# A change to a kernel

A Trainium2 kernel in raw Bass. Each change is traced through the code before it is run; then its result is given, and at the end why.

## The inputs

From the reference program:

~~~python
kernel_name = 'mk_sandwich_d1_jaxref_r4_f5bb2b'
~~~

The reference program's inputs, by name, type and shape:

~~~text
L0_attn_x: float32 [8, 512, 256]
L0_attn_Wqk_t: float32 [256, 256]
L0_attn_Wv_t: float32 [256, 256]
L0_attn_Wo_t: float32 [256, 256]
L0_attn_tau_t: float32 [16, 1, 1]
L0_attn_Wqk_c: float32 [256, 256]
L0_attn_Wv_c: float32 [256, 256]
L0_attn_Wo_c: float32 [256, 256]
L0_attn_tau_c: float32 [8, 1, 1]
L0_attn_ln1_w: float32 [256]
L0_attn_ln1_b: float32 [256]
L0_attn_ln2_w: float32 [256]
L0_attn_ln2_b: float32 [256]
L0_attn_gamma1: float32 [256]
L0_attn_gamma2: float32 [256]
L0_ffn_w_router: float32 [256, 8]
L0_ffn_w1: float32 [8, 256, 1024]
L0_ffn_b1: float32 [8, 1024]
L0_ffn_w2: float32 [8, 1024, 256]
L0_ffn_b2: float32 [8, 256]
~~~

## The kernel

This version passes the check below. Parts that the changes do not touch are left out, as marked.

~~~python
import collections
import math
import struct
from contextlib import ExitStack
import numpy as np
import concourse.bass as bass
from concourse import mybir
B, N, D = 8, 512, 256
H, DH = 16, 16
CH, CDH = 8, 32
NE, HID = 8, 1024
EPS = 1e-5
# ... lines 13 to 111 left out
def at_least(eng, sem, value):
    if not isinstance(value, int) or value > 0:
# ... lines 114 to 126 left out
    def wait(self, spare=None):
# ... lines 128 to 130 left out
def program(nc, x, weights, vecs, consts, experts1, experts2, out):
# ... lines 132 to 140 left out
    with outer:
# ... lines 142 to 219 left out
        SQ = sb("SQ", [P, KC, N], f32)
# ... lines 221 to 241 left out
        qf_ready, sq_ready, qp_ready, np_ready = sem("qf_ready"), sem("sq_ready"), sem("qp_ready"), sem("np_ready")
# ... lines 243 to 286 left out
        def others_emptied(pe, b):
            if isinstance(b, int) and b + BEHIND >= B:
                pe.wait_ge(pre_free, PRE_USES * B)
            else:
                pe.wait_ge(pre_free, PRE_USES * (b + BEHIND) + 5)
        def late_bank(b):
            return PB[:, 0, :] if isinstance(b, int) and b >= B - 2 else PA[:, :]
        def bank(b, j):
            if isinstance(b, int) and b == 0 and j in (1, 2):
                return PB[:, j - 1, :]
            return PA[:, :]
        def sync_program(sp):
            xv = x.rearrange("(b p c) e -> b p c e", p=P, c=C)
            sp.dma_start(X[:, 0:C, :], xv[0]).then_inc(x_loaded, 16)
            sp.dma_start(VV[:, :], vecs).then_inc(v_loaded, 16)
            sp.dma_start(KT[:, :], consts).then_inc(v_loaded, 16)
            wview = weights.rearrange("p (w k n) -> p w k n", w=6, k=KC)
            sp.dma_start(WA[:, :, :, :], wview[:, 0:2]).then_inc(w_loaded, 16)
            sp.dma_start(WB[:, 1:4, :, :], wview[:, 3:6]).then_inc(w_rest, 16)
            for h in range(H // KC):
                q, g = h % 4, h // 4
                at = 32 * q + DH * g
                sp.dma_start(WB[at:at + DH, 0, :, :], wview[DH * h:DH * h + DH, 2]).then_inc(w_rest, 16)
            for b in range(1, B):
                sp.dma_start(X[:, C * b:C * b + C, :], xv[b]).then_inc(x_rest, 16)
            sp.wait_ge(setup_pool, 5)
            def store(b, m):
                wait_alone(sp, qp_ready, KC * b + m + 1, alone)
                for g in (2 * m, 2 * m + 1):
                    at_least(sp, op_loaded[g], LOADS * b)
                for k in range(3):
                    sp.dma_start(qs[m][k].rearrange("d h n -> h d n"), QP[:, m, k, :]).then_inc(q_stored[m], 16)
            def store_norms(b):
                wait_alone(sp, np_ready, b + 1, alone)
                for g in range(GROUPS):
                    at_least(sp, op_loaded[g], LOADS * b)
                sp.dma_start(ns.rearrange("x h n -> h x n"), NP[:, :, :]).then_inc(n_stored, 16)
            def load(b, m):
                wait_alone(sp, q_stored[m], PARTS * (b + 1), alone)
                at_least(sp, s_full, UNITS * b - UNITS // 2 * (1 - m))
                for g in (2 * m, 2 * m + 1):
                    if not (isinstance(b, int) and b == 0 and g == 0):
                        load_keys(sp, b, g)
                        load_queries(sp, b, g)
            def clear(b):
                sp.dma_start(rows.rearrange("(e b p r) f -> b p e (r f)", e=NE, b=B, p=P)[ds(b, 1)]
                             .rearrange("a p e f -> (a p) e f"),
                             ZERO[:, :].unsqueeze(1).to_broadcast([P, NE, C * ROW])).then_inc(rows_clear, 16)
            def att(b, par, pos, first):
                if pos == 0:
                    load(b, 1)
                if pos == 9:
                    clear(b)
                if isinstance(b, int) and b == B - 2 and pos == 4:
                    sp.dma_start(ys.rearrange("(p n r) e -> p n (r e)", p=P, r=C),
                                 ZERO[:, 0:C * D].unsqueeze(1).to_broadcast([P, TOK // P // C + DUMPS // C, C * D])).then_inc(choices_clear, 16)
            do = {"att": att}
            def sq(b, par):
                store(b, 0)
                store_norms(b)
                if isinstance(b, int) and b == 0:
                    sp.wait_ge(q_stored[0], PARTS)
                    load_queries(sp, b, 0)
                store(b, 1)
                load(b, 0)
            do["sq"] = sq
            return do
        def gpsimd_program(pool):
            g = nc.gpsimd
            two_ones = struct.unpack("<f", struct.pack("<I", 0x3F803F80))[0]
            pool.sem_inc(rows_free, 1)
            g.memset(HALF[:, :, :], -0.5).then_inc(half_ready, 1)
            pool.wait_ge(half_ready, 1)
            g.memset(OPA[6 * DH:KA, :, :].bitcast(f32), two_ones).then_inc(setup_pool, 1)
            pool.wait_ge(setup_pool, 1)
            g.memset(AT[:, :, :], 0.0).then_inc(setup_pool, 1)
            g.memset(ZERO[:, :], 0.0).then_inc(setup_pool, 1)
            g.memset(COUNT[:, :, :], 0.0).then_inc(setup_pool, 1)
            def rest_of_setup():
                pool.wait_ge(z1_ready, 1)
                pool.wait_ge(setup_pool, 4)
                g.memset(OPB[6 * DH:KA, :, :].bitcast(f32), two_ones).then_inc(setup_pool, 1)
                pool.wait_ge(setup_pool, 5)
# ... lines 370 to 375 stand in the diff
            do["qk0"], do["qk1"] = qk(0), qk(1)
            def residual(b, par):
                mus, rss = SM2[:, 4, :], SM2[:, 5, :]
                pool.wait_ge(rs_ready, b + 1)
                at_least(pool, x1_ready, 4 * b)
                g.tensor_copy(mus, MU[:, ds(C * b, C)]).then_inc(x1_links, 1)
                g.tensor_copy(rss, RS[:, ds(C * b, C)]).then_inc(x1_links, 1)
                pool.wait_ge(x1_links, 3 * b + 2)
                g.tensor_tensor(mus, mus, rss, ALU.mult).then_inc(x1_links, 1)
            do["residual"] = residual
            def prefix(b, par):
                pool.wait_ge(rows_clear, 16 * (b + 1))
                wait_alone(pool, slot_ready, b + 1, alone)
                for c in range(C):
                    for k in range(2):
                        g.indirect_dma_start(out=rows, out_offset=IND(ap=SLOT[:, k, c:c + 1], axis=0),
                                             in_=PAY[:, c, :], in_offset=None).then_inc(sent, 16)
                pool.wait_ge(sent, 16 * 2 * C * (b + 1))
                pool.sem_inc(rows_free, 1)
            do["prefix"] = prefix
            def norm1(b, par):
                if isinstance(b, int) and b == 0:
                    pool.wait_ge(setup_pool, 4)
                pool.wait_ge(var1_ready, b + 1)
                g.tensor_tensor(SM[:, 3, :, :], SM[:, 0, :, :], HALF[:, 0:2, :], ALU.pow).then_inc(root1_ready, 1)
                if isinstance(b, int) and b == 0:
                    rest_of_setup()
            do["norm1"] = norm1
            def proj(b, par):
                pool.wait_ge(var2_ready, b + 1)
                g.tensor_tensor(SM2[:, 3, :], SM2[:, 0, :], HALF[:, 0, :], ALU.pow).then_inc(root2_ready, 1)
            do["proj"] = proj
            def end_root(b, n):
                pool.wait_ge(var3_ready, 2 * b + n + 1)
                g.tensor_tensor(SM2[:, 2, :], SM2[:, 1, :], HALF[:, 0, :], ALU.pow).then_inc(root3_ready, 1)
            def chan(b, par):
                end_root(b, 0)
            do["chan"] = chan
            def chan_stats(b, par):
                end_root(b, 1)
            do["chan_stats"] = chan_stats
            return do
        def scalar_program(act):
            a = nc.scalar
            act.wait_ge(half_ready, 1)
            a.activation(WARM[:, :], HALF[:, 0, :], ACT.Exp)
            for half in range(2):
                a.activation(VA[:, half, :, :, :].rearrange("p c h d -> p (c h d)"), HALF[:, 0, 0:1].to_broadcast([P, C * H * 32]),
                             ACT.Copy, scale=-2.0).then_inc(ones_ready, 1)
            act.wait_ge(v_loaded, 32)
            do = {}
            def take(b, j):
                act.wait_ge(pre_full, PRE_USES * b + j + 1)
            def takep(b, j):
                act.wait_ge(post_full, POST_USES * b + j + 1)
                return PB[:, j % 2, :]
            def affine(dst, src, w, bias):
                return a.activation(dst, src, ACT.Identity, scale=w, bias=bias)
            def xt(k):
                def step(b, par):
                    take(b, k)
                    affine(XT[:, k, :], bank(b, k), vec("ln1_w")[:, k:k + 1], vec("ln1_b")[:, k:k + 1]).then_inc(pre_free, 1)
                return step
            do["xt0"], do["xt1"] = xt(0), xt(1)
            def qk(m):
                def step(b, par):
                    take(b, 2 + m)
                    at_least(act, sq_ready, KC * b)
# ... lines 444 to 449 stand in the diff
            def residual(b, par):
                at_least(act, x1_added, b)
                act.wait_ge(x1_links, 3 * b + 3)
                for c in range(C):
                    a.activation(X1[:, c, :], X[:, ds(C * b + c, 1), :].rearrange("p a e -> p (a e)"), ACT.Identity,
                                 scale=SM2[:, 5, c:c + 1], bias=SM2[:, 4, c:c + 1]).then_inc(x1_ready, 1)
            do["residual_rows"] = residual
            def vv(i):
                def step(b, par):
                    take(b, 5 + i)
                    at_least(act, pv_done, SETS * (b - 1))
                    if isinstance(b, int) and b == 0:
# ... lines 462 to 468 stand in the diff
            do["v0"], do["v1"] = vv(0), vv(1)
            def x2t(b, par):
                for k in range(KC):
                    affine(X2T[:, k, :], takep(b, 2 + k), vec("ln2_w")[:, k:k + 1], vec("ln2_b")[:, k:k + 1]
                           ).then_inc(post_free[k], 1)
            do["x2t"] = x2t
            def qkc(b, par):
                for i in range(2):
                    a.copy(QC[:, 2 * i:2 * i + 2, :], takep(b, 4 + i).rearrange("p (c e) -> p c e", c=2)
                           ).then_inc(post_free[i], 1)
            do["qkc"] = qkc
            def mixc(b, par):
                a.copy(MB[:, :, :], takep(b, 8).rearrange("p (k e) -> p k e", k=2)).then_inc(post_free[0], 1)
            do["mix"] = mixc
            def weff(b, par):
                a.copy(WE[:, :, :], takep(b, 9).rearrange("p (k e) -> p k e", k=2)).then_inc(post_free[1], 1)
            do["weff"] = weff
            def z3t(k):
                def step(b, par):
                    act.wait_ge(late_full, LATE_USES * b + k + 1)
                    a.copy(Z3T[:, k, :], late_bank(b)).then_inc(late_free, 1)
                return step
            do["z3t0"], do["z3t1"] = z3t(0), z3t(1)
            def att(b, par, pos, first):
                s = pos // 2
                if first and pos == 0:
                    act.wait_ge(setup_done, 1)
                if pos % 2 == 0:
                    at_least(act, pv_done, SETS * b + s - 1)
                for i in range(2):
                    h = 2 * (pos % 2) + i
                    u = 4 * s + h
                    act.wait_ge(s_full, UNITS * b + u + 1)
                    a.activation(E[:, s % 2, h, :, :], PS[:, u % 2, :, :], ACT.Exp,
                                 scale=vec("tau_t")[:, 4 * (s // 2) + h:4 * (s // 2) + h + 1]).then_inc(e_ready, 1)
            do["att"] = att
            def evacuate(b, g):
                act.wait_ge(pv_done, SETS * b + 2 * g + 2)
                if g == 0:
                    at_least(act, otn_ready, KC * b)
                a.copy(OT[:, g, :], PO[:, :]).then_inc(po_read, 1)
            def att_end(b, par, pos, first):
                if pos % 4 == 1:
                    if pos > 1:
                        evacuate(b, pos // 4 - 1)
                    elif not first:
                        evacuate(b - 1, GROUPS - 1)
            do["att_end"] = att_end
            do["drain1"] = lambda b, par: evacuate(b, GROUPS - 1)
            def soft_c(b, par):
                act.wait_ge(l_ready, b + 1)
                for k in range(2):
                    a.activation(LX[:, k, :], L[:, k, :], ACT.Exp, bias=LS[:, 1, k:k + 1],
                                 accum_out=LS[:, 2, k:k + 1]).then_inc(lx_ready, 1)
            do["soft_c"] = soft_c
            def soft(b, par):
                act.wait_ge(lg_ready, b + 1)
                a.activation(PR[:, :, :], LG[:, :, :], ACT.Exp).then_inc(pr_ready, 1)
            do["soft"] = soft
            return do
        def vector_program(dve):
            v = nc.vector
            post.eng = ends.eng = late.eng = dve
            for i in range(2):
                dve.sem_inc(post_free[i], 1)
            def scales():
                dve.wait_ge(v_loaded, 32)
                dve.wait_ge(w_rest, 16 * (1 + H // KC))
                v.tensor_scalar_mul(vec("tau_t"), vec("tau_t"), 2.0 / math.sqrt(DH))
                v.tensor_scalar_mul(vec("tau_c"), vec("tau_c"), 2.0 / math.sqrt(N))
                for k in range(KC):
                    v.tensor_tensor(mat(wo, k), mat(wo, k), vec("gamma1"), ALU.mult)
                    last = v.tensor_tensor(mat(woc, k), mat(woc, k), vec("gamma2"), ALU.mult)
                last.then_inc(setup_done, 1)
                dve.wait_ge(setup_done, 1)
                dve.wait_ge(setup_pool, 5)
            early = Chain(dve, early_links, 2 * C + 2)
            pre = Chain(dve, pre_links, 2 * KC + 3)
            def take(b, j):
                dve.wait_ge(pre_full, PRE_USES * b + j + 1)
# ... lines 549 to 554 left out
            def norm1(b, par):
                early.at(b)
                if isinstance(b, int) and b == 0:
                    dve.wait_ge(x_loaded, 16)
                if isinstance(b, int) and b == 1:
# ... lines 560 to 573 left out
            def z1(b, par):
# ... lines 575 to 582 left out
                if isinstance(b, int) and b == 0:
# ... lines 584 to 776 left out
            def begin(b, par):
                if isinstance(b, int) and b == B - 3:
# ... lines 779 to 786 left out
        def tensor_program(pe):
# ... lines 788 to 792 left out
            def give(b, j):
                if isinstance(b, int) and b == 0 and j < 4:
# ... lines 795 to 799 left out
                return bank(b, j)
            def give_late(b, j):
                if j == 0:
                    others_emptied(pe, b)
                    if isinstance(b, int) and b == B - 2:
# ... lines 805 to 857 left out
            def qk(m):
                def step(b, par):
                    ps = give(b, 2 + m)
                    if isinstance(b, int) and b == 0:
# ... lines 862 to 867 left out
            def sq(b, par):
                ps = give(b, 4)
                for m in range(KC):
                    pe.wait_ge(sq_ready, KC * b + m + 1)
                    i = t.matmul(ps[0:H, :], const("indicator")[:, H * m:H * m + H], SQ[:, m, :], start=(m == 0), stop=(m == KC - 1))
# ... lines 873 to 894 left out
            def proj(b, par):
                if isinstance(b, int) and b == 0:
# ... lines 897 to 900 left out
            def x2t(b, par):
                pe.wait_ge(z2_ready, b + 1)
                if isinstance(b, int) and b == B - 1:
# ... lines 904 to 1081 left out
    S, at = LEFT, [0]
# ... lines 1083 to 1168 left out
def stage2(nc, made, tables, tables_ready, const, rows, ys, experts1, experts2, begun, PB, X, out):
# ... lines 1170 to 1255 left out
    def gpsimd(pool, do):
# ... lines 1257 to 1299 left out
        def begin(b, par):
            if isinstance(b, int) and b == B - 3:
# ... lines 1302 to 1692 left out
~~~

## The check

Each version is built for the chip and then run in the instruction-level simulator with its race detector on. The run must end, and the outputs must be finite and agree with the reference within bounds. A version can fail by a data race, a semaphore race, a deadlock, NaN or inf, wrong values, a read of memory that it has not written, or a refusal by the build. The simulator fills memory that was never written with NaN and refuses most reads of bytes that still belong to an earlier tile.

## Change 1, to the kernel above

~~~diff
--- before.py
+++ after.py
@@ -370,6 +370,8 @@
             do = {}
             def qk(m):
                 def step(b, par):
+                    if isinstance(b, int) and b == 0 and m == 1:
+                        return
                     pool.wait_ge(qf_ready, KC * b + m + 1)
                     g.tensor_tensor(SQ[:, m, :], QF[:, m, :], QF[:, m, :], ALU.mult).then_inc(sq_ready, 1)
                 return step
@@ -444,6 +446,9 @@
                     at_least(act, qp_ready, KC * b)
                     at_least(act, q_stored[m], PARTS * b)
                     a.copy(QF[:, m, :], bank(b, 2 + m)).then_inc(qf_ready, 1)
+                    if isinstance(b, int) and b == 0 and m == 1:
+                        act.wait_ge(sq_ready, 1)
+                        a.activation(SQ[:, m, :], bank(b, 2 + m), ACT.Square).then_inc(sq_ready, 1)
                     a.copy(QP[:, m, 0, :], bank(b, 2 + m)).then_inc(pre_free, 1)
                 return step
             do["qk0"], do["qk1"] = qk(0), qk(1)
@@ -462,7 +467,7 @@
                         act.wait_ge(ones_ready, 2)
                     a.copy(VA[:, par, 2 * i:2 * i + 2, :, 0:DH],
                            PA[:, :].rearrange("p (c h d) -> p c h d", c=2, h=H)).then_inc(pre_free, 1)
-                    if isinstance(b, int) and b == 0 and i == 1:
+                    if isinstance(b, int) and b == 0 and i == 0:
                         act.wait_ge(q_stored[0], PARTS)
                         load_keys(act, b, 0)
                 return step
~~~

### Trace

1. The diff, hunk by hunk.
 - Hunk 1, Pool `qk`: for b = 0, m = 1 the step returns early, dropping `wait_ge(qf_ready, 2)` and the multiply into `SQ[:, 1, :]` with its `sq_ready` increment.
 - Hunk 2, ScalarE `qk`: for b = 0, m = 1, between the copy to `QF` and the copy to `QP`, it adds a wait `sq_ready >= 1` and a `Square` from `bank(0, 3)` into `SQ[:, 1, :]`, incrementing `sq_ready`.
 - Hunk 3, ScalarE `vv`: the wait on `q_stored[0]` and `load_keys(act, 0, 0)` move from i = 1 to i = 0.

2. Count of `sq_ready`. Before: Pool adds 1 per (b, m), so block b ends at 2b + 2. After: block 0 has Pool's 1 for m = 0 and ScalarE's 1 for m = 1, total 2. Block 1 continues with Pool's 3 and 4; block 7 ends at 16. TensorE's `pe.wait_ge(sq_ready, KC * b + m + 1)` keeps its values.

3. Could the two incrementers be mixed up? ScalarE waits `sq_ready >= 1` before its Square, and only Pool's m = 0 multiply can supply that. Value 2 needs ScalarE's increment. Value 3 comes from Pool at b = 1, m = 0, after `qf_ready >= 3`. That increment is ScalarE's copy at b = 1, m = 0, behind `at_least(act, sq_ready, 2)`, which needs the Square complete. Every value has one source, in a chained order.

4. Does the dropped Pool wait `qf_ready >= 2` carry anything else? Pool's next wait on that semaphore is `qf_ready >= 3`, which implies it. Its m = 0 multiply at b = 1 writes `SQ[:, 0, :]`, read by TensorE's block 0 `sq` matmul. In the passing code the printed chain through ScalarE's take orders that: `take(1, 2)` needs `pre_full >= PRE_USES + 3`, later in TensorE's in-order matmuls than block 0's use 4. For `SQ[:, 1, :]` at b = 1 Pool writes after `qf_ready >= 4`, behind the same take. The write after ScalarE's Square is ordered by step 3.

5. The Square's operands. `bank(0, 3)`: j = 3 is not in (1, 2), so it is `PA[:, :]`, a PSUM bank of fp32. `SQ` is `[P, KC, N]` f32 in SBUF; `SQ[:, 1, :]` is `[P, 512]`, the shape copied to `QF`. ScalarE reads PSUM and writes SBUF legally. Square has the cheap 1 ULP budget in the Trainium skill's ScalarE page, so squaring raw PSUM instead of `QF` differs at most by QF's rounding, toward the exact value. A table load, if any, is inserted by the compiler.

6. Is PA still held during the Square? `take(0, 3)` waits `pre_full >= 4`, and the release is `pre_free` on the later `QP` copy, same engine. ScalarE's queue is strict FIFO, but completion of the Square before the release matters: the copy issues after it and reads the same bank, and increments on an in-order engine fire after the earlier read. TensorE cannot overwrite PA before that.

7. Does the ScalarE wait deadlock? Pool's m = 0 step needs `qf_ready >= 1`, from ScalarE's `qk0` copy. Pool's predecessors: `norm1` at b = 0, then `rest_of_setup`, needing `z1_ready >= 1`, which VectorE produces before TensorE's transposes and hence before `QF` exists. `qk0` completes on ScalarE without Pool for b = 0. So the wait ends, provided Pool's order has `qk0` before anything depending on `QP` of m = 1; the list order is left out, but Pool formerly ran `qk0` before `qk1` too.

8. Hunk 3. In `vv(0)` ScalarE now waits `q_stored[0] >= PARTS` before `vv(1)`. Who raises it? SP's `store(0, 0)` waits `qp_ready >= 1` and issues three stores of `QP[:, 0]`. `PARTS` includes the three, and no printed line adds ScalarE-side stores. SP then does `store_norms(0)`, which waits `np_ready >= 1`, but after `store(0, 0)`. Does `qp_ready >= 1` need ScalarE's `v1`? `QP` parts 1 and 2 are made by VectorE from `QP[:, 0, 0]`, after `qk0`'s `pre_free`, in lines left out.

9. Could VectorE's block 0 work stand behind something that needs use 6 of `pre`? Its `pre` chain lies around uses 2 to 4 (q, squares, norms), with `v0` and `v1` being uses 5 and 6. The release of use 5, `pre_free` on the `VA` copy, precedes the new wait, so TensorE can go on to use 6 even while ScalarE stands there. Only use 6's copy and later ScalarE work are delayed; nothing printed makes `QP` of m = 0 depend on them.

10. Are the keys' reads ordered? `load_keys(act, 0, 0)` follows the same wait on `q_stored[0]`, so the DRAM source is written. Its destination OPA was memset by Pool (`setup_pool` 1); the printed act code waits for neither in the old or new place. OPA rows `6 * DH:KA` are set there, and the key rows are presumably below. The memset precedes `norm1` on Pool, which precedes z1 and hence `q_stored[0]`. The move by one `v` step loses only the wait `take(0, 6)`, whose chain does not guard OPA in block 0.

11. Weighing. The riskiest access is the Square of PA into `SQ[:, 1, :]`; it is closed by `take`, by the later `pre_free`, and by `at_least(act, sq_ready, KC * b)`. The residual risk is the unseen VectorE order behind the earlier `q_stored` wait. The forecast is that it passes.

Verdict before the run: it passes the check (chance of passing: 77 in 100).

### Result

The version passed the check. It also gave the right result on a Trainium2 chip.

## Why change 1 passed

A near version failed with a data race:

~~~text
RaceCondition: Single-core race (core 0)
READ(SQ) without proper synchronization with prior op WRITE(SQ) which is Pool instruction #13, but this READ is only synchronized with Pool instructions through #11.
Prior Instruction I-1184 :  PL TensorTensor wait:S[qf_ready]>=1 out=[dt.float32@SQ_set:[[1024, 128], [1, 512]]] in=[dt.float32@QF_set:[[1024, 128], [1, 512]], dt.float32@QF_set:[[1024, 128], [1, 512]]] op=AluOpType.mult  update:S[sq_ready]++1
[cut]
~~~

From that version to this one:

~~~diff
--- before.py
+++ after.py
@@ -448,4 +448,5 @@
                     a.copy(QF[:, m, :], bank(b, 2 + m)).then_inc(qf_ready, 1)
                     if isinstance(b, int) and b == 0 and m == 1:
+                        act.wait_ge(sq_ready, 1)
                         a.activation(SQ[:, m, :], bank(b, 2 + m), ACT.Square).then_inc(sq_ready, 1)
                     a.copy(QP[:, m, 0, :], bank(b, 2 + m)).then_inc(pre_free, 1)
~~~

The risky place is `sq_ready` in block 0. It now has two incrementers, Pool for m = 0 and ScalarE's `Square` for m = 1, because the Pool step returns early. TensorE's `pe.wait_ge(sq_ready, KC * b + m + 1)` counts increments and not which engine made them. At m = 0 it needs 1, and the matmul then reads `SQ[:, 0, :]`.

The line that keeps it right is `act.wait_ge(sq_ready, 1)`, ahead of the `Square`. Only Pool's m = 0 multiply can supply that first count, so 1 means `SQ[:, 0, :]` is written and 2 means `SQ[:, 1, :]` is too.

The near version lacks exactly that line. Its message names I-1184, Pool's multiply, with `wait:S[qf_ready]>=1`, which is the block 0, m = 0 write, as the unordered write before a READ of `SQ`. The reader is cut off; it is likely TensorE's matmul, released at 1 by ScalarE's increment. The counting rule comes from the code, the race from the message.

Block 1 stays separate: `at_least(act, sq_ready, KC * b)` asks for 2 before ScalarE's copy supplies `qf_ready` 3 for Pool.

The trace in hindsight. The forecast was right. Step 3 decided it: one source for each `sq_ready` value. Step 5 is false in "differs at most by QF's rounding, toward the exact value": the message prints `dt.float32@QF_set`, so storing the fp32 bank in `QF` rounds nothing. Step 11 does not name the deciding wait: in block 0 `at_least(act, sq_ready, KC * b)` has the value 0, and it orders Pool's block 1 writes after the `Square`; `act.wait_ge(sq_ready, 1)` keeps block 0's count right. Step 6's claim that increments "fire after the earlier read" is an inference from the Trainium skill's strict FIFO, which speaks of the queue. Step 7's "without Pool" is too broad: ScalarE first stands at `act.wait_ge(half_ready, 1)`, which Pool's memset of `HALF` supplies; `qk0` at b = 0 only needs nothing from Pool's `qk` steps. Steps 7 to 10 rest partly on left-out lines: step order, `PARTS`, the later parts of `QP`, and the target of `load_keys`. The pass settles the doubt about the earlier `q_stored` wait for the simulator; the reported chip run was right too.

To carry over. When one of a semaphore's increments moves to another engine, check that each value waited for can come from only one set of increments, and, where a wait asks for less than all of them, find what makes the new incrementer follow the old one.
